# A change to a kernel

A Trainium2 kernel in raw Bass. Each change is traced through the code before it is run; then its result is given, and at the end why.

## The inputs

The reference program's inputs, by name, type and shape:

~~~text
x: float32 [32, 112, 256]
ctx_1024: float32 [32, 375, 256]
L0_attn_norm_w: float32 [256]
L0_attn_norm_b: float32 [256]
L0_attn_qkv_w: float32 [768, 256]
L0_attn_qkv_b: float32 [768]
L0_attn_proj_w: float32 [256, 256]
L0_attn_proj_b: float32 [256]
L0_xattn_w_cq: float32 [256]
L0_xattn_b_cq: float32 []
L0_xattn_w_c: float32 [256]
L0_xattn_b_c: float32 []
L0_xattn_w_q: float32 [256]
L0_xattn_b_q: float32 []
L0_xattn_W_l: float32 [256, 1024]
L0_xattn_b_l: float32 [256]
L0_ffn_gate_w: float32 [8, 256]
L0_ffn_correction_bias: float32 [8]
L0_ffn_Wg: float32 [8, 256, 128]
L0_ffn_Wu: float32 [8, 256, 128]
L0_ffn_Wd: float32 [8, 128, 256]
L0_ffn_Wg_s: float32 [256, 128]
L0_ffn_Wu_s: float32 [256, 128]
L0_ffn_Wd_s: float32 [128, 256]
~~~

## The kernel

This version passes the check below. Parts that the changes do not touch are left out, as marked.

~~~python
from contextlib import ExitStack
import numpy as np
import concourse.bass as bass
from concourse import mybir
F32 = mybir.dt.float32
F32R = mybir.dt.float32r
ALU = mybir.AluOpType
ACT = mybir.ActivationFunctionType
AX = mybir.AxisListType.X
P = 128
STREAMS = 4
LN_EPS = 1e-5
NEXP = 8
EXPERT_SCALE = 2.5
ROUTE_TINY = 1e-20
FFN_TOKENS = 512
FFN_TILES = FFN_TOKENS // P
def is_first(g):
    return isinstance(g, int) and g == 0
def f32(ap):
    return ap.bitcast(F32)
def decoder_layer(nc, x, ctx, ctx_t, norm_w, norm_b, qkv_wt, qk_b, v_b, proj_wt, proj_b, w_cq, b_cq, w_c, b_c,
                  w_q, b_q, wl_t, b_l, gate_t, corr, wg, wu, wd, wg_s, wu_s, wd_s, ident_in, tri8_in,
                  tri4_in, diag_in, out):
    B, L, D = x.shape
    S = ctx.shape[1]
    KB = D // P
    I = wg.shape[2]
    G = STREAMS
    NGRP = B // G
    SB = 125
    NSB = S // SB
    SP_ = S + S % 2
    TOK = G * L
    PAIRS = G // 2
    ATT_SCALE = float(1.0 / np.sqrt(L))
    NT = B * L
    NG2 = NT // FFN_TOKENS
    NE = NEXP + 1
    assert D == 256 and I == P and NSB * SB == S and NG2 * FFN_TOKENS == NT and NG2 % 2 == 1
    x2_dram = nc.dram_tensor("x2_scratch", (NT, D), F32, kind="Internal").ap()
    cw_dram = nc.dram_tensor("cw_scratch", (2, NEXP, FFN_TOKENS), F32, kind="Internal").ap()
    def mm3(pe, dst, a_hi, a_lo, b_hi, b_lo, first, last, **kw):
        pe.matmul(dst, a_lo, b_hi, start=first, stop=False, **kw)
        pe.matmul(dst, a_hi, b_lo, start=False, stop=False, **kw)
        return pe.matmul(dst, a_hi, b_hi, start=False, stop=last, **kw)
    outer = ExitStack()
    with outer:
        bank = [outer.enter_context(nc.psum_tensor(f"bank{n}", [P, 512], F32)) for n in range(8)]
# ... lines 50 to 55 stand in the diff
            def sem(name):
                return c1.enter_context(nc.semaphore(name))
            v_bank = bank[6:8]
            z_bank = bank[4:6]
            m_bank = bank[6]
            ctxf = sb("ctxf", [P, G, NSB, D])
# ... lines 62 to 76 left out
            mhalf, eps, one, mone, pheld = (sb(n, [L, G]) for n in ("mhalf", "eps", "one", "mone", "pheld"))
# ... lines 78 to 92 stand in the diff
            ct = sb("ct", [P, G, KB, L])
# ... lines 94 to 98 left out
            ctx_hi, ctx_lo = sb("ctx_hi", [SB, G, NSB, D], F32R), sb("ctx_lo", [SB, G, NSB, D], F32R)
            ctxt_hi, ctxt_lo = sb("ctxt_hi", [P, G, KB, SP_], F32R), sb("ctxt_lo", [P, G, KB, SP_], F32R)
            smx2, ssum2, sinv2 = sb("smx2", [L, G]), sb("ssum2", [L, G]), sb("sinv2", [L, G])
            m4 = sb("m4", [L, G])
# ... lines 103 to 108 stand in the diff
            x4_hi, x4_lo = cw_hi, cw_lo
            w_in, wpl_in, late_in, x_in = sem("qkv_weights_in"), sem("proj_and_l_weights_in"), sem("constants_in"), sem("x_in")
            cx_in = [sem(f"context{j}_in") for j in range(G)]
# ... lines 112 to 120 left out
            v_mm, v_hi_ok, v_lo_ok = sem("v_product"), sem("v_hi_ready"), sem("v_lo_ready")
            sc_mm, smx_ok, exp_ok, sinv_ok = sem("scores_product"), sem("scores_max"), sem("scores_exp"), sem("scores_inv_sum")
            w_hi_ok, w_lo_ok = sem("probs_hi_ready"), sem("probs_lo_ready")
            g_mm, g_hi_ok, g_lo_ok = sem("probs_proj_product"), sem("probs_proj_hi"), sem("probs_proj_lo")
            ao_mm, x1_ok, st2_ok, mv2_ok = sem("attention_out"), sem("x1_ready"), sem("ln2_stats"), sem("ln2_moments")
# ... lines 126 to 129 left out
            cx_hi_ok, cx_lo_ok = sem("context_hi_ready"), sem("context_lo_ready")
# ... lines 131 to 147 left out
            def _(sp):
# ... lines 149 to 170 left out
                def group(i, last):
                    batch = sp.snap(G * i)
                    if not last:
# ... lines 174 to 176 left out
                        sp.dma_start(xt[:, :, :], x_tiles[:, bass.ds(batch + G, G), :]).then_inc(x_in, 16)
                        for j in range(G):
                            sp.wait_ge(cx_lo_ok, G * i + j + 1)
# ... lines 180 to 183 left out
                    sp.dma_start(x2_tiles[:, bass.ds(batch, G), :], x1[:, :, :]).then_inc(x2_st, 16)
                sp.wait_ge(w_split, QKV_SPLITS)
                sp.wait_ge(bias_mm, 1)
                for j in range(2, G):
# ... lines 188 to 195 stand in the diff
                for k in range(KB):
                    pe.matmul(m_bank[0:L, :], nb_wide[:, k, :], wqkv_f[:, k, 0:2 * D], start=(k == 0), stop=(k == KB - 1))
                for half in range(KB):
# ... lines 199 to 210 left out
                def group(i, last_group):
# ... lines 212 to 226 left out
                    def v_product(half):
                        pe.wait_ge(h_lo_ok, ev[G - 1])
                        n = slice(2 * D + half * P, 2 * D + (half + 1) * P)
                        for k in range(KB):
                            last = mm3(pe, v_bank[half][:, 0:TOK], wqkv_hi[:, k, n], wqkv_lo[:, k, n], h_hi[:, k, :], h_lo[:, k, :],
                                       k == 0, k == KB - 1)
                        last.then_inc(v_mm, 1)
# ... lines 234 to 265 left out
                    def similarity(j):
                        pe.wait_ge(cw_lo_ok, ev[j])
                        pe.wait_ge(c_lo_ok, ev[j])
                        pe.wait_ge(cx_lo_ok, ev[j])
                        for k in range(KB):
                            last = mm3(pe, bank[j][0:L, 0:SP_], cw_hi[:, j, k, :], cw_lo[:, j, k, :], ctxt_hi[:, j, k, :],
                                       ctxt_lo[:, j, k, :], k == 0, k == KB - 1)
                        last.then_inc(s_mm, 1)
# ... lines 274 to 284 stand in the diff
                    probs_proj(1)
# ... lines 286 to 335 left out
                    for j in range(G):
# ... lines 337 to 339 left out
                        for k in range(2 * KB):
                            t = slice(k * L, (k + 1) * L)
                            mm3(pe, z_of(j), op_hi[j][:, t], op_lo[j][:, t], wl_hi[:, KB + k, :], wl_lo[:, KB + k, :], False, False,
                                skip_group_check=True)
                            if j == 0 and k == 0:
# ... lines 345 to 351 stand in the diff
                        for k in range(KB):
                            last = mm3(pe, z_of(j), x4_hi[:, j, k, :], x4_lo[:, j, k, :], wl_hi[:, 3 * KB + k, :],
                                       wl_lo[:, 3 * KB + k, :], False, k == KB - 1, skip_group_check=True)
# ... lines 355 to 363 left out
            def _(act):
# ... lines 365 to 372 left out
                def context_hi(i, j):
                    act.wait_ge(cx_in[j], 32 * (i + 1))
                    act.activation(ctxt_hi[:, j, :, 0:S], ctxtf[:, j, :, :], ACT.Copy)
                    act.activation(ctx_hi[:, j, :, :], ctxf[0:SB, j, :, :], ACT.Copy).then_inc(cx_hi_ok, 1)
# ... lines 377 to 381 left out
                def group(i, last):
# ... lines 383 to 393 left out
                    def probs_high(j):
# ... lines 395 to 398 left out
                        w.then_inc(w_hi_ok, 1)
                    def v_high(half):
                        act.wait_ge(v_mm, KB * i + half + 1)
                        act.activation(v_hi[:, half, :], v_bank[half][:, 0:TOK], ACT.Identity,
                                       bias=v_bias[:, half:half + 1]).then_inc(v_hi_ok, 1)
                    def probs_proj_high(j):
                        act.wait_ge(g_mm, ev[j])
                        act.activation(op_hi[j][:, :], bank[j][:, :], ACT.Copy).then_inc(g_hi_ok, 1)
                    def c_high(j):
                        act.wait_ge(t_c, ev[j])
                        tc = bank[j][:, 0:KB * L].rearrange("p (k t) -> p k t", k=KB)
                        act.activation(ct[:, j, :, :], tc, ACT.Copy).then_inc(ct_ok, 1)
                        act.activation(c_hi[:, j, :, :], tc, ACT.Copy).then_inc(c_hi_ok, 1)
                    def c_weighted_high(j):
# ... lines 413 to 424 stand in the diff
                    exps(2)
                    probs_high(1)
# ... lines 427 to 432 stand in the diff
                    probs_proj_high(3)
# ... lines 434 to 445 left out
                    for j in range(G):
                        act.wait_ge(t_a, ev[j])
                        act.activation(op_hi[j][0:SB, 0:NSB * L], bank[j][0:SB, 0:NSB * L], ACT.Copy).then_inc(a_hi_ok, 1)
                    act.wait_ge(mneg_ok, i + 1)
                    act.activation(mexp[:, :], m_bank[0:G, 0:L], ACT.Exp, bias=mneg[:, :], accum_out=msum[:, :]).then_inc(mexp_ok, 1)
                    for j in range(G):
                        act.wait_ge(c2q_mm, ev[j])
                        act.wait_ge(sinv2_ok, ev[j])
                        act.activation(tmp[j][0:L, 0:D], bank[j][0:L, 0:D], ACT.Copy, scale=sinv2[:, j:j + 1]).then_inc(c2q_ok, 1)
                    for j in range(G):
                        act.wait_ge(t_x, ev[j])
# ... lines 457 to 468 stand in the diff
                act.activation(wl_hi[:, :, :], wl_f[:, :, :], ACT.Copy).then_inc(w2_hi_ok, 1)
                h_high(0)
                for j in range(3):
                    context_hi(0, j)
# ... lines 473 to 476 left out
            def _(pool):
# ... lines 478 to 508 left out
                def group(i, last):
# ... lines 510 to 535 left out
                    for j in range(G):
                        pool.wait_ge(c_ok, ev[j])
                        pool.tensor_tensor(x1[:, j, :], x1[:, j, :], bl_wide[:, :], ALU.add).then_inc(x1b_ok, 1)
                    if not last:
# ... lines 540 to 545 stand in the diff
                context_lo(0, 0)
                context_lo(0, 1)
                with pool.Fori(0, NGRP - 1) as i:
# ... lines 549 to 551 left out
            def _(dve):
                def ln1_moments(g):
# ... lines 554 to 556 left out
                    for j in range(G):
                        dve.bn_stats(st1[:, j, :], xt[:, j, :]).then_inc(st1_ok, 1)
# ... lines 559 to 575 left out
                def group(i, last):
# ... lines 577 to 604 left out
                    def v_low(half):
                        dve.wait_ge(v_hi_ok, KB * i + half + 1)
                        dve.scalar_tensor_tensor(v_lo[:, half, :], v_bank[half][:, 0:TOK], v_bias[:, half:half + 1],
                                                 f32(v_hi[:, half, :]), ALU.add, ALU.subtract).then_inc(v_lo_ok, 1)
                    def probs_proj_low(j):
                        dve.wait_ge(g_hi_ok, ev[j])
                        dve.tensor_tensor(op_lo[j][:, :], bank[j][:, :], f32(op_hi[j][:, :]), ALU.subtract).then_inc(g_lo_ok, 1)
                    def c_low(j):
                        dve.wait_ge(c_hi_ok, ev[j])
                        dve.tensor_tensor(c_lo[:, j, :, :], bank[j][:, 0:KB * L].rearrange("p (k t) -> p k t", k=KB),
                                          f32(c_hi[:, j, :, :]), ALU.subtract).then_inc(c_lo_ok, 1)
                    def c_weighted_low(j):
                        dve.wait_ge(cw_hi_ok, ev[j])
                        dve.tensor_tensor(cw_lo[:, j, :, :], ctw[:, j, :, :], f32(cw_hi[:, j, :, :]), ALU.subtract).then_inc(cw_lo_ok, 1)
                    def qk_biased(j):
                        dve.wait_ge(qk_mm, ev[j])
                        dve.tensor_tensor(tmp[j][0:L, :], bank[j][0:L, :], qk_bias[:, :], ALU.add).then_inc(qk_f_ok, 1)
# ... lines 622 to 628 stand in the diff
                    inv_sum(0)
# ... lines 630 to 635 left out
                    probs_low(1)
# ... lines 637 to 642 stand in the diff
                    probs_proj_low(3)
                    dve.wait_ge(res_ok, G * (i + 1))
                    dve.wait_ge(x2_st, 16 * (i + 1))
# ... lines 646 to 684 left out
                    for j in range(G):
# ... lines 686 to 689 left out
                        dve.tensor_tensor(op_lo[j][0:SB, 0:NSB * L], bank[j][0:SB, 0:NSB * L], f32(op_hi[j][0:SB, 0:NSB * L]),
                                          ALU.subtract).then_inc(a_lo_ok, 1)
# ... lines 692 to 694 left out
                    dve.tensor_scalar(mrow[:, :], mexp[:, :], minv[:, 0:1], None, ALU.mult).then_inc(mrow_ok, 1)
# ... lines 696 to 702 stand in the diff
                            dve.tensor_copy(b4[:, :], m_bank[0:L, P:P + G]).then_inc(b4_ok, 1)
                            dve.wait_ge(b4_ok, i + 1)
                            dve.tensor_tensor(bm[:, :, :], diag[:, :, :], b4[:, :].unsqueeze(2).to_broadcast([L, G, G]),
                                              ALU.mult).then_inc(bm_ok, 1)
                    for j in range(G):
                        dve.wait_ge(x_hi_ok, ev[j])
                        dve.tensor_tensor(op_lo[j][:, 0:2 * KB * L], bank[j][:, 0:2 * KB * L], f32(op_hi[j][:, 0:2 * KB * L]),
                                          ALU.subtract).then_inc(x_lo_ok, 1)
# ... lines 711 to 715 left out
                    dve.wait_ge(q2c_ok, i + 1)
# ... lines 717 to 727 stand in the diff
                        dve.wait_ge(z_mm, PAIRS * i + q + 1)
                        dve.tensor_tensor(x1[:, 2 * q:2 * q + 2, :], z_bank[q][0:L, :].rearrange("p (g d) -> p g d", g=2),
                                          x1[:, 2 * q:2 * q + 2, :], ALU.add).then_inc(x2_ok, 1)
                dve.memset(mhalf[:, :], -0.5).then_inc(consts, 1)
# ... lines 732 to 737 stand in the diff
                dve.wait_ge(x2_ok, PAIRS)
# ... lines 739 to 744 left out
                dve.tensor_scalar(nwq[:, :], nw[:, :], ATT_SCALE, None, ALU.mult).then_inc(nwq_ok, 1)
                dve.wait_ge(nwq_ok, 1)
                parts = [(slice(0, D), nwq), (slice(D, 3 * D), nw)]
                for k in range(KB):
                    for n, scale in parts:
                        dve.tensor_scalar(wqkv_hi[:, k, n], wqkv_f[:, k, n], scale[:, k:k + 1], None, ALU.mult).then_inc(w_split, 1)
# ... lines 751 to 764 left out
                dve.tensor_tensor(wp_lo[:, :, :], wp_f[:, :, :], f32(wp_hi[:, :, :]), ALU.subtract).then_inc(w2_split, 1)
                dve.tensor_tensor(wl_lo[:, :, :], wl_f[:, :, :], f32(wl_hi[:, :, :]), ALU.subtract).then_inc(w2_split, 1)
# ... lines 767 to 771 left out
                group(NGRP - 1, True)
        with ExitStack() as c2:
            def sb(name, shape, dt=F32):
# ... lines 775 to 799 stand in the diff
            gsum, grank, gmask = (sb(n, [P, T, 4]) for n in ("gsum", "grank", "gmask"))
            g_gt, g_eq = sb("g_gt", [P, T, 4, 4]), sb("g_eq", [P, T, 4, 4])
            e_gt, e_eq = sb("e_gt", [P, T, 8, 8]), sb("e_eq", [P, T, 8, 8])
            erank, wsum, winv = sb("erank", [P, T, NEXP]), sb("wsum", [P, T]), sb("winv", [P, T])
            cwt = sb("cwt", [NEXP, FFN_TOKENS])
            cw_wide = [sb(f"cw_wide{p}", [P, NEXP, FFN_TOKENS]) for p in range(2)]
            sg = [sb(f"sg{b}", [P, FFN_TOKENS]) for b in range(2)]
            af = [sb(f"af{b}", [P, FFN_TOKENS]) for b in range(2)]
# ... lines 808 to 832 stand in the diff
                    sp.wait_ge(cwt_ok, g + 1)
# ... lines 834 to 836 left out
                def store(g, p):
# ... lines 838 to 856 stand in the diff
                        store(g - 1, 1 - p)
                        sp.wait_ge(out_st, 16 * g)
                        sp.wait_ge(wk_in, 64)
                    load_x2(g + 1, 1 - p)
# ... lines 861 to 867 stand in the diff
                    group(2 * it + 1, 1, True)
# ... lines 869 to 871 left out
                store(NG2 - 1, 0)
# ... lines 873 to 884 stand in the diff
                        pe.matmul(h_bank[0][0:2 * NEXP, :], gate[:, k, :], h3_lo[p][:, k, :], start=(k == 0), stop=False)
                        last = pe.matmul(h_bank[0][0:2 * NEXP, :], gate[:, k, :], h3_hi[p][:, k, :], start=False, stop=(k == KB - 1))
                    last.then_inc(lg_mm, 1)
                def turn_logits(g):
                    for t in range(T):
                        last = pe.transpose(h_bank[1][:, t * 2 * NEXP:(t + 1) * 2 * NEXP], lgt[:, t * P:(t + 1) * P],
                                            ident[0:2 * NEXP, 0:2 * NEXP])
                    last.then_inc(t_lg, 1)
                def turn_cw(g):
                    pe.wait_ge(route, ROUTE_STEPS * (g + 1))
                    for t in range(T):
                        last = pe.transpose(h_bank[0][0:NEXP, t * P:(t + 1) * P], cw[:, t, :], ident[:, :])
                    last.then_inc(t_cw, 1)
                def gate_up(g, p, n):
# ... lines 899 to 909 stand in the diff
                    e, b = ORDER[n], n % (AHEAD + 1)
                    pe.wait_ge(a_lo_ok, NE * g + n + 1)
                    if n == 0 and not is_first(g):
# ... lines 913 to 930 stand in the diff
# ... lines 931 to 933 left out
                        elif not is_first(g):
                            down(g - 1, NE + n - AHEAD)
                        if n == 2 and not last:
# ... lines 937 to 947 stand in the diff
# ... lines 948 to 950 left out
                for n in range(NE - AHEAD, NE):
# ... lines 952 to 961 stand in the diff
# ... lines 962 to 964 left out
                def copy_cw(g):
                    act.wait_ge(t_cw, g + 1)
                    if not is_first(g):
                        act.wait_ge(cw_st, 16 * g)
                    act.activation(cwt[:, :], h_bank[0][0:NEXP, :], ACT.Copy).then_inc(cwt_ok, 1)
# ... lines 970 to 977 stand in the diff
                    act.activation(sg[b][:, :], g_bank[b][:, :], ACT.Silu).then_inc(sg_ok, 1)
                def act_high(g, p, n):
                    act.wait_ge(af_ok, NE * g + n + 1)
                    act.activation(a_hi[n % (AHEAD + 1)][:, :], af[(p + n) % 2][:, :], ACT.Copy).then_inc(a_hi_ok, 1)
                def group(g, p, last):
# ... lines 983 to 995 stand in the diff
                        if not last:
                            if n == 2:
# ... lines 998 to 1008 stand in the diff
# ... lines 1009 to 1011 left out
# ... lines 1012 to 1024 stand in the diff
                    if n == 1:
                        pool.wait_ge(cw_in, 16 * (g + 1))
# ... lines 1027 to 1065 stand in the diff
                    dve.wait_ge(lg2_ok, g + 1)
                    dve.tensor_tensor(lg[:, :, :], lg2[:, :, 0:NEXP], lg2[:, :, NEXP:2 * NEXP], ALU.add).then_inc(lg_ok, 1)
# ... lines 1068 to 1110 left out
                def product(g, p, n):
                    b = (p + n) % 2
                    dve.wait_ge(gu_mm, 2 * (NE * g + n) + 2)
                    if n == 0:
                        dve.wait_ge(sg_ok, NE * g + 1)
                    else:
                        dve.wait_ge(sgw_ok, NEXP * g + n)
                    dve.tensor_tensor(af[b][:, :], u_bank[b][:, :], sg[b][:, :], ALU.mult).then_inc(af_ok, 1)
                def act_low(g, p, n):
                    b = n % (AHEAD + 1)
                    dve.wait_ge(a_hi_ok, NE * g + n + 1)
                    dve.tensor_tensor(a_lo[b][:, :], af[(p + n) % 2][:, :], f32(a_hi[b][:, :]), ALU.subtract).then_inc(a_lo_ok, 1)
                def finish(g, p, nth):
                    dve.wait_ge(y_mm, g + 1)
                    dve.wait_ge(x2_in[p], 16 * nth)
                    for q in range(2):
                        x2q = x2t[p][:, 2 * q:2 * q + 2, :]
# ... lines 1128 to 1139 stand in the diff
                        product(g, p, n)
                        if n == 1 and not is_first(g):
# ... lines 1142 to 1168 stand in the diff
                split_low(1)
# ... lines 1170 to 1176 left out
def kernel(**inputs):
# ... lines 1178 to 1180 left out
    D = a["x"].shape[2]
# ... lines 1182 to 1203 left out
~~~

## The check

Each version is built for the chip and then run in the instruction-level simulator with its race detector on. The run must end, and the outputs must be finite and agree with the reference within bounds. A version can fail by a data race, a semaphore race, a deadlock, NaN or inf, wrong values, a read of memory that it has not written, or a refusal by the build. The simulator fills memory that was never written with NaN and refuses most reads of bytes that still belong to an earlier tile.

## Change 1, to the kernel above

~~~diff
--- before.py
+++ after.py
@@ -50,6 +50,69 @@
         ident = outer.enter_context(nc.sbuf_tensor("ident", [P, P], F32))
         held = outer.enter_context(nc.sbuf_tensor("held", [P, 1 + STREAMS], F32))
         x2_st = outer.enter_context(nc.semaphore("x2_stored"))
+        def osb(name, shape, dt=F32):
+            return outer.enter_context(nc.sbuf_tensor(name, shape, dt))
+        def osem(name):
+            return outer.enter_context(nc.semaphore(name))
+        T = FFN_TILES
+        assert T == G and FFN_TOKENS >= TOK and KB * TOK >= 2 * KB * I + D
+        h_bank = bank[6:8]
+        x1 = osb("x1", [L, G, D])
+        h3 = osb("h3", [P, T, D])
+        x2n = osb("x2n", [P, T, D])
+        h3_hi0, h3_lo0 = osb("h3_hi0", [P, KB, FFN_TOKENS], F32R), osb("h3_lo0", [P, KB, FFN_TOKENS], F32R)
+        shared_hi, shared_lo = osb("shared_hi", [P, KB * TOK], F32R), osb("shared_lo", [P, KB * TOK], F32R)
+        mhalf2, eps2 = osb("mhalf2", [P, T]), osb("eps2", [P, T])
+        st3, mv3, r3a, r3 = osb("st3", [P, T, 6]), osb("mv3", [P, T, 2]), osb("r3a", [P, T]), osb("r3", [P, T])
+        x2n_in, half_ok = osem("norm_x2_in"), osem("mhalf_set")
+        st3_ok, mv3_ok, r3a_ok, r3_ok, h3_ok = osem("ln3_stats"), osem("ln3_moments"), osem("ln3_var_eps"), osem("ln3_rstd"), osem("h3_ready")
+        t_h3, h3_hi_ok, h3_lo_ok = osem("h3_transposed"), osem("h3_hi_ready"), osem("h3_lo_ready")
+        shared_in, shared_hi_ok, shared_lo_ok = osem("shared_expert_in"), osem("shared_expert_hi"), osem("shared_expert_lo")
+        x2_g = x2_dram.rearrange("(t p) d -> p t d", p=P)
+        GU = 2 * KB * I
+        def gate_up_weights(w):
+            return w[:, 0:GU].rearrange("p (h k n) -> p h k n", h=2, k=KB)
+        def load_norm(sp, g):
+            sp.dma_start(x2n[:, :, :], x2_g[:, bass.ds(T * g, T), :]).then_inc(x2n_in, 16)
+        def turn_h3(pe, g):
+            pe.wait_ge(h3_ok, T * (g + 1))
+            for k in range(KB):
+                for t in range(T):
+                    last = pe.transpose(h_bank[k][:, t * P:(t + 1) * P], h3[:, t, k * P:(k + 1) * P], ident[:, :])
+                last.then_inc(t_h3, 1)
+        def h3_high(act, g, h3_hi):
+            for k in range(KB):
+                act.wait_ge(t_h3, KB * g + k + 1)
+                act.activation(h3_hi[:, k, :], h_bank[k][:, :], ACT.Copy).then_inc(h3_hi_ok, 1)
+        def rstd3(pool, g):
+            pool.wait_ge(mv3_ok, T * (g + 1))
+            if not is_first(g):
+                pool.wait_ge(h3_ok, T * g)
+            pool.tensor_tensor(r3a[:, :], mv3[:, :, 1], eps2[:, :], ALU.add).then_inc(r3a_ok, 1)
+            pool.wait_ge(r3a_ok, g + 1)
+            pool.tensor_tensor(r3[:, :], r3a[:, :], mhalf2[:, :], ALU.pow).then_inc(r3_ok, 1)
+        def moments3(dve, g):
+            dve.wait_ge(x2n_in, 16 * (g + 1))
+            if not is_first(g):
+                dve.wait_ge(r3_ok, g)
+            for t in range(T):
+                dve.bn_stats(st3[:, t, :], x2n[:, t, :]).then_inc(st3_ok, 1)
+            dve.wait_ge(st3_ok, T * (g + 1))
+            dve.tensor_copy(held[:, 0:1], mhalf2[:, 0:1])
+            for t in range(T):
+                dve.bn_aggr(mv3[:, t, :], st3[:, t, :]).then_inc(mv3_ok, 1)
+        def normalise3(dve, g):
+            dve.wait_ge(r3_ok, g + 1)
+            dve.wait_ge(mv3_ok, T * (g + 1))
+            if not is_first(g):
+                dve.wait_ge(t_h3, KB * g)
+            for t in range(T):
+                dve.tensor_scalar(h3[:, t, :], x2n[:, t, :], mv3[:, t, 0:1], r3[:, t:t + 1], ALU.subtract,
+                                  ALU.mult).then_inc(h3_ok, 1)
+        def h3_low(dve, g, h3_hi, h3_lo):
+            for k in range(KB):
+                dve.wait_ge(h3_hi_ok, KB * g + k + 1)
+                dve.tensor_tensor(h3_lo[:, k, :], h_bank[k][:, :], f32(h3_hi[:, k, :]), ALU.subtract).then_inc(h3_lo_ok, 1)
         with ExitStack() as c1:
             def sb(name, shape, dt=F32):
                 return c1.enter_context(nc.sbuf_tensor(name, shape, dt))
@@ -78,15 +141,13 @@
             xt = sb("xt", [L, G, D])
             st1, mv1 = sb("st1", [L, G, 6]), sb("mv1", [L, G, 2])
             ln1 = sb("ln1", [L, 10, G])
-            hh = sb("hh", [L, G, D])
-            res = sb("res", [L, G, D])
-            h_hi, h_lo = sb("h_hi", [P, KB, TOK], F32R), sb("h_lo", [P, KB, TOK], F32R)
-            v_hi, v_lo = sb("v_hi", [P, KB, TOK], F32R), sb("v_lo", [P, KB, TOK], F32R)
+            hh, res = h3[0:L, :, :], x2n[0:L, :, :]
+            h_hi, h_lo = h3_hi0[:, :, 0:TOK], h3_lo0[:, :, 0:TOK]
+            v_hi, v_lo = (v[:, :].rearrange("p (k t) -> p k t", k=KB) for v in (shared_hi, shared_lo))
             op_hi = [sb(f"op_hi{j}", [P, 512], F32R) for j in range(G)]
             op_lo = [sb(f"op_lo{j}", [P, 512], F32R) for j in range(G)]
             tmp = [tmp_all[:, j, :] for j in range(G)]
             smx, ssum, sinv = sb("smx", [P, G, 2]), sb("ssum", [P, G, 2]), sb("sinv", [P, G, 2])
-            x1 = sb("x1", [L, G, D])
             st2, mv2, r2a, r2 = sb("st2", [L, G, 6]), sb("mv2", [L, G, 2]), sb("r2a", [L, G]), sb("r2", [L, G])
             c = sb("c", [L, G, D])
             cwc, rdot = sb("cwc", [L, D]), sb("rdot", [L, G])
@@ -103,6 +164,8 @@
             mneg, msum, minv = sb("mneg", [G, 1]), sb("msum", [G, 1]), sb("minv", [G, 1])
             mexp, mrow = sb("mexp", [G, L]), sb("mrow", [G, L])
             b4 = sb("b4", [L, G])
+            shared_f = ctxf[:, 0, :, :].rearrange("p b d -> p (b d)")
+            assert GU + D == NSB * D
             bm = sb("bm", [L, G, G])
             q2c_row, q2c = sb("q2c_row", [G, D]), sb("q2c", [P, KB, G])
             x4 = ctw
@@ -188,8 +251,14 @@
                     load_context(0, j)
                 with sp.Fori(0, NGRP - 1) as i:
                     group(i, False)
+                sp.wait_ge(cx_lo_ok, G * (NGRP - 1) + 1)
+                for half, w in enumerate((wg_s, wu_s)):
+                    sp.dma_start(gate_up_weights(shared_f)[:, half, :, :], w.rearrange("(k p) n -> p k n", p=P)).then_inc(shared_in, 16)
+                sp.dma_start(shared_f[:, GU:GU + D], wd_s).then_inc(shared_in, 16)
+                sp.wait_ge(x1_ok, G * NGRP)
+                sp.wait_ge(x2_st, 16 * (NGRP - 1))
+                load_norm(sp, 0)
                 group(NGRP - 1, True)
-                sp.wait_ge(x2_st, 16 * (NGRP + 1))
             @block.tensor
             def _(pe):
                 pe.wait_ge(wide, 1)
@@ -274,11 +343,11 @@
                     v_product(0)
                     qk_product(0)
                     qk_product(1)
-                    v_product(1)
                     qk_product(2)
                     qk_product(3)
                     scores(0)
                     scores(1)
+                    v_product(1)
                     scores(2)
                     scores(3)
                     probs_proj(0)
@@ -345,7 +414,9 @@
                                 for h in range(KB):
                                     last = pe.transpose(m_bank[:, h * G:(h + 1) * G], q2c_row[:, h * P:(h + 1) * P], ident[0:G, 0:G])
                                 last.then_inc(t_q, 1)
-                    if not last_group:
+                    if last_group:
+                        turn_h3(pe, 0)
+                    else:
                         turn_h(i + 1)
                     pe.wait_ge(x4_lo_ok, i + 1)
                     for j in range(G):
@@ -413,12 +484,11 @@
                         act.wait_ge(ctw_ok, ev[j])
                         act.activation(cw_hi[:, j, :, :], ctw[:, j, :, :], ACT.Copy).then_inc(cw_hi_ok, 1)
                     v_high(0)
+                    context_hi(i, 3)
                     qk_high(0)
-                    v_high(1)
                     qk_high(1)
                     qk_high(2)
                     qk_high(3)
-                    context_hi(i, 3)
                     exps(0)
                     probs_high(0)
                     exps(1)
@@ -427,6 +497,7 @@
                     exps(3)
                     probs_high(2)
                     probs_high(3)
+                    v_high(1)
                     probs_proj_high(0)
                     probs_proj_high(1)
                     probs_proj_high(2)
@@ -457,12 +528,17 @@
                         act.activation(op_hi[j][:, 0:2 * KB * L], bank[j][:, 0:2 * KB * L], ACT.Copy).then_inc(x_hi_ok, 1)
                         if j % 2 and not last:
                             context_hi(i + 1, j // 2)
+                        if j == 1 and last:
+                            act.wait_ge(shared_in, 48)
+                            act.activation(shared_hi[:, 0:GU + D], shared_f[:, :], ACT.Copy).then_inc(shared_hi_ok, 1)
                     act.wait_ge(x4_ok, i + 1)
                     act.activation(x4_hi[:, :, :, :], x4[:, :, :, :], ACT.Copy).then_inc(x4_hi_ok, 1)
                     if not last:
                         context_hi(i + 1, 2)
                         h_high(i + 1)
                         residual(i + 1)
+                    else:
+                        h3_high(act, 0, h3_hi0)
                 residual(0)
                 act.wait_ge(wpl_in, 32)
                 act.activation(wp_hi[:, :, :], wp_f[:, :, :], ACT.Copy)
@@ -540,6 +616,8 @@
                         ln1_scalars(i + 1)
                         context_lo(i + 1, 0)
                         context_lo(i + 1, 1)
+                    else:
+                        rstd3(pool, 0)
                 pool.wait_ge(consts, 6)
                 ln1_scalars(0)
                 pool.wait_ge(late_in, 16 * LATE_LOADS)
@@ -622,7 +700,6 @@
                     v_low(0)
                     qk_biased(0)
                     qk_biased(1)
-                    v_low(1)
                     qk_biased(2)
                     qk_biased(3)
                     score_max(0)
@@ -637,6 +714,7 @@
                     inv_sum(3)
                     probs_low(2)
                     probs_low(3)
+                    v_low(1)
                     probs_proj_low(0)
                     probs_proj_low(1)
                     probs_proj_low(2)
@@ -696,7 +774,9 @@
                     for j in range(G):
                         dve.wait_ge(c2q_ok, ev[j])
                         dve.tensor_tensor(tmp[j][0:L, D:2 * D], tmp[j][0:L, 0:D], c[:, j, :], ALU.mult).then_inc(x3_ok, 1)
-                        if j == 0 and not last:
+                        if j == 0 and last:
+                            moments3(dve, 0)
+                        elif j == 0:
                             ln1_moments(i + 1)
                         if j == 1:
                             dve.wait_ge(t_b, i + 1)
@@ -717,11 +797,17 @@
                     for k in range(KB):
                         w = dve.tensor_tensor(x4[:, :, k, :], ct[:, :, k, :], q2c[:, k, :].unsqueeze(2).to_broadcast([P, G, L]), ALU.mult)
                     w.then_inc(x4_ok, 1)
-                    if not last:
+                    if last:
+                        normalise3(dve, 0)
+                    else:
                         normalise_h(i + 1)
                     dve.wait_ge(x4_hi_ok, i + 1)
                     dve.tensor_tensor(x4_lo[:, :, :, :], x4[:, :, :, :], f32(x4_hi[:, :, :, :]), ALU.subtract).then_inc(x4_lo_ok, 1)
-                    if not last:
+                    if last:
+                        h3_low(dve, 0, h3_hi0, h3_lo0)
+                        dve.wait_ge(shared_hi_ok, 1)
+                        dve.tensor_tensor(shared_lo[:, 0:GU + D], shared_f[:, :], f32(shared_hi[:, 0:GU + D]), ALU.subtract).then_inc(shared_lo_ok, 1)
+                    else:
                         h_low(i + 1)
                     dve.wait_ge(x1b_ok, G * (i + 1))
                     for q in range(PAIRS):
@@ -732,6 +818,8 @@
                 dve.memset(eps[:, :], LN_EPS).then_inc(consts, 1)
                 dve.memset(one[:, :], 1.0).then_inc(consts, 1)
                 dve.memset(mone[:, :], -1.0).then_inc(consts, 1)
+                dve.memset(mhalf2[:, :], -0.5).then_inc(half_ok, 1)
+                dve.memset(eps2[:, :], LN_EPS).then_inc(half_ok, 1)
                 dve.memset(held[:, 0:1], 0.0).then_inc(x2_st, 16)
                 dve.wait_ge(x2_st, 16)
                 dve.memset(held[:, 0:1], 0.0).then_inc(x2_ok, PAIRS)
@@ -775,25 +863,19 @@
                 return c2.enter_context(nc.sbuf_tensor(name, shape, dt))
             def sem(name):
                 return c2.enter_context(nc.semaphore(name))
-            T = FFN_TILES
-            g_bank, u_bank, y_bank, h_bank = bank[0:2], bank[2:4], bank[4:6], bank[6:8]
+            g_bank, u_bank, y_bank = bank[0:2], bank[2:4], bank[4:6]
             ORDER = [NEXP] + list(range(NEXP))
             AHEAD = 2
-            wgu_f = sb("wgu_f", [P, NE, 2, KB, I])
-            wd_f = sb("wd_f", [P, NE, D])
-            wgu_hi, wgu_lo = sb("wgu_hi", [P, NE, 2, KB, I], F32R), sb("wgu_lo", [P, NE, 2, KB, I], F32R)
-            wd_hi, wd_lo = sb("wd_hi", [P, NE, D], F32R), sb("wd_lo", [P, NE, D], F32R)
+            w_f = [sb(f"w_f{e}", [P, GU + D]) for e in range(NEXP)]
+            w_hi = [sb(f"w_hi{e}", [P, GU + D], F32R) for e in range(NEXP)] + [shared_hi]
+            w_lo = [sb(f"w_lo{e}", [P, GU + D], F32R) for e in range(NEXP)] + [shared_lo]
             gate_f = sb("gate_f", [P, KB, NEXP])
             gate = sb("gate", [P, KB, 2 * NEXP], F32R)
             corr_w = sb("corr_w", [P, NEXP])
             tri8, tri4 = sb("tri8", [P, 8, 8]), sb("tri4", [P, 4, 4])
-            mhalf2, eps2 = sb("mhalf2", [P, T]), sb("eps2", [P, T])
-            x2n = sb("x2n", [P, T, D])
             x2t = [sb(f"x2t{p}", [P, T, D]) for p in range(2)]
-            st3, mv3, r3a, r3 = sb("st3", [P, T, 6]), sb("mv3", [P, T, 2]), sb("r3a", [P, T]), sb("r3", [P, T])
-            h3 = sb("h3", [P, T, D])
-            h3_hi = [sb(f"h3_hi{p}", [P, KB, FFN_TOKENS], F32R) for p in range(2)]
-            h3_lo = [sb(f"h3_lo{p}", [P, KB, FFN_TOKENS], F32R) for p in range(2)]
+            h3_hi = [h3_hi0, sb("h3_hi1", [P, KB, FFN_TOKENS], F32R)]
+            h3_lo = [h3_lo0, sb("h3_lo1", [P, KB, FFN_TOKENS], F32R)]
             lgt = sb("lgt", [2 * NEXP, FFN_TOKENS])
             lg2 = sb("lg2", [P, T, 2 * NEXP])
             lg, den, score, scorec, choice, wsel, cw = (sb(n, [P, T, NEXP]) for n in ("lg", "den", "score", "scorec", "choice", "wsel", "cw"))
@@ -808,25 +890,20 @@
             a_hi = [sb(f"a_hi{b}", [P, FFN_TOKENS], F32R) for b in range(AHEAD + 1)]
             a_lo = [sb(f"a_lo{b}", [P, FFN_TOKENS], F32R) for b in range(AHEAD + 1)]
             wk_in = sem("routing_constants_in")
-            wx_in = [sem(f"expert{e}_in") for e in range(NE)]
-            x2n_in, x2_in = sem("norm_x2_in"), [sem(f"x2_{p}_in") for p in range(2)]
+            wx_in = [sem(f"expert{e}_in") for e in range(NEXP)]
+            x2_in = [sem(f"x2_{p}_in") for p in range(2)]
             out_st = sem("out_stored")
-            w_hi_ok, w_lo_ok, gate_hi_ok, gate_ok, half_ok = sem("expert_hi"), sem("expert_lo"), sem("gate_hi"), sem("gate_ready"), sem("mhalf_set")
-            st3_ok, mv3_ok, r3a_ok, r3_ok, h3_ok = sem("ln3_stats"), sem("ln3_moments"), sem("ln3_var_eps"), sem("ln3_rstd"), sem("h3_ready")
-            t_h3, h3_hi_ok, h3_lo_ok = sem("h3_transposed"), sem("h3_hi_ready"), sem("h3_lo_ready")
+            w_hi_ok, w_lo_ok, gate_hi_ok, gate_ok = sem("expert_hi"), sem("expert_lo"), sem("gate_hi"), sem("gate_ready")
             lg_mm, lgt_ok, t_lg, lg2_ok, lg_ok, eneg_ok = sem("logits_product"), sem("logits_copied"), sem("logits_transposed"), sem("logits_halves"), sem("logits_ready"), sem("logits_exp")
             route = sem("routing_step")
             t_cw, cwt_ok, cw_st, cw_in = sem("cw_transposed"), sem("cw_copied"), sem("cw_stored"), sem("cw_in")
             gu_mm, sg_ok, sgw_ok, af_ok, a_hi_ok, a_lo_ok = sem("gate_up_product"), sem("silu_ready"), sem("silu_weighted"), sem("act_ready"), sem("act_hi"), sem("act_lo")
             y_mm, out_ok = sem("down_product"), sem("out_ready")
-            x2_g = x2_dram.rearrange("(t p) d -> p t d", p=P)
             out_g = out.rearrange("b l d -> (b l) d").rearrange("(t p) d -> p t d", p=P)
             ROUTE_STEPS = 23
             block = c2.enter_context(nc.Block())
             @block.sync
             def _(sp):
-                def load_norm(g):
-                    sp.dma_start(x2n[:, :, :], x2_g[:, bass.ds(T * g, T), :]).then_inc(x2n_in, 16)
                 def load_x2(g, p):
                     sp.dma_start(x2t[p][:, :, :], x2_g[:, bass.ds(T * g, T), :]).then_inc(x2_in[p], 16)
                 def spread_cw(g, p):
@@ -838,19 +915,17 @@
                     sp.wait_ge(out_ok, 2 * (g + 1))
                     sp.wait_ge(wk_in, 64)
                     sp.dma_start(out_g[:, bass.ds(T * g, T), :], x2t[p][:, :, :]).then_inc(out_st, 16)
-                load_norm(0)
                 sp.dma_start(corr_w[:, :], corr.partition_broadcast(P)).then_inc(wk_in, 16)
                 sp.dma_start(tri8[:, :, :], tri8_in.partition_broadcast(P)).then_inc(wk_in, 16)
                 sp.dma_start(tri4[:, :, :], tri4_in.partition_broadcast(P)).then_inc(wk_in, 16)
                 sp.dma_start(gate_f[:, :, :], gate_t.rearrange("(k p) n -> p k n", p=P)).then_inc(wk_in, 16)
-                for e in ORDER:
-                    for half, (w, ws) in enumerate(((wg, wg_s), (wu, wu_s))):
-                        src = ws if e == NEXP else w[e]
-                        sp.dma_start(wgu_f[:, e, half, :, :], src.rearrange("(k p) n -> p k n", p=P)).then_inc(wx_in[e], 16)
-                    sp.dma_start(wd_f[:, e, :], wd_s if e == NEXP else wd[e]).then_inc(wx_in[e], 16)
+                for e in range(NEXP):
+                    for half, w in enumerate((wg, wu)):
+                        sp.dma_start(gate_up_weights(w_f[e])[:, half, :, :], w[e].rearrange("(k p) n -> p k n", p=P)).then_inc(wx_in[e], 16)
+                    sp.dma_start(w_f[e][:, GU:GU + D], wd[e]).then_inc(wx_in[e], 16)
+                sp.wait_ge(x2_st, 16 * (NGRP + 1))
                 load_x2(0, 0)
-                sp.wait_ge(h3_ok, T)
-                load_norm(1)
+                load_norm(sp, 1)
                 spread_cw(0, 0)
                 def group(g, p, more):
                     if not is_first(g):
@@ -861,7 +936,7 @@
                     if more:
                         sp.wait_ge(h3_ok, T * (g + 2))
                         sp.wait_ge(wk_in, 64)
-                        load_norm(g + 2)
+                        load_norm(sp, g + 2)
                     spread_cw(g + 1, 1 - p)
                 group(0, 0, True)
                 with sp.Fori(0, NG2 // 2 - 1) as it:
@@ -873,12 +948,6 @@
                 sp.wait_ge(out_st, 16 * NG2)
             @block.tensor
             def _(pe):
-                def turn_h3(g):
-                    pe.wait_ge(h3_ok, T * (g + 1))
-                    for k in range(KB):
-                        for t in range(T):
-                            last = pe.transpose(h_bank[k][:, t * P:(t + 1) * P], h3[:, t, k * P:(k + 1) * P], ident[:, :])
-                        last.then_inc(t_h3, 1)
                 def logits(g, p):
                     pe.wait_ge(h3_lo_ok, KB * (g + 1))
                     for k in range(KB):
@@ -899,11 +968,11 @@
                     e, b = ORDER[n], (p + n) % 2
                     if n >= 2 or not is_first(g):
                         pe.wait_ge(af_ok, NE * g + n - 1)
-                    if is_first(g):
-                        pe.wait_ge(w_lo_ok, n + 1)
+                    if is_first(g) and n:
+                        pe.wait_ge(w_lo_ok, n)
                     for half, dst in enumerate((g_bank[b], u_bank[b])):
                         for k in range(KB):
-                            last = mm3(pe, dst[:, :], wgu_hi[:, e, half, k, :], wgu_lo[:, e, half, k, :], h3_hi[p][:, k, :],
+                            last = mm3(pe, dst[:, :], gate_up_weights(w_hi[e])[:, half, k, :], gate_up_weights(w_lo[e])[:, half, k, :], h3_hi[p][:, k, :],
                                        h3_lo[p][:, k, :], k == 0, k == KB - 1)
                         last.then_inc(gu_mm, 1)
                 def down(g, n):
@@ -913,18 +982,22 @@
                         pe.wait_ge(out_ok, 2 * g)
                     for t in range(T):
                         s = slice(t * P, (t + 1) * P)
-                        last = mm3(pe, y_bank[t // 2][:, (t % 2) * D:(t % 2 + 1) * D], a_hi[b][:, s], a_lo[b][:, s], wd_hi[:, e, :],
-                                   wd_lo[:, e, :], n == 0 and t % 2 == 0, n == NE - 1, skip_group_check=True)
+                        last = mm3(pe, y_bank[t // 2][:, (t % 2) * D:(t % 2 + 1) * D], a_hi[b][:, s], a_lo[b][:, s], w_hi[e][:, GU:GU + D],
+                                   w_lo[e][:, GU:GU + D], n == 0 and t % 2 == 0, n == NE - 1, skip_group_check=True)
                     if n == NE - 1:
                         last.then_inc(y_mm, 1)
                 def group(g, p, last):
                     for n in range(NE):
                         gate_up(g, p, n)
                         if n == 0 and is_first(g):
+                            pe.wait_ge(lgt_ok, 1)
+                            turn_logits(0)
+                        if n == 1 and is_first(g):
                             turn_cw(0)
+                            pe.wait_ge(cwt_ok, 1)
                         if not last:
                             if n == 1:
-                                turn_h3(g + 1)
+                                turn_h3(pe, g + 1)
                             if n == 3:
                                 pe.wait_ge(lgt_ok, g + 2)
                             if n == 7:
@@ -937,11 +1010,8 @@
                             logits(g + 1, 1 - p)
                         if n == 3 and not last:
                             turn_logits(g + 1)
-                turn_h3(0)
                 pe.wait_ge(gate_ok, 1)
                 logits(0, 0)
-                pe.wait_ge(lgt_ok, 1)
-                turn_logits(0)
                 group(0, 0, False)
                 with pe.Fori(0, NG2 // 2 - 1) as it:
                     group(2 * it + 1, 1, False)
@@ -952,10 +1022,6 @@
                     down(NG2 - 1, n)
             @block.scalar
             def _(act):
-                def h3_high(g, p):
-                    for k in range(KB):
-                        act.wait_ge(t_h3, KB * g + k + 1)
-                        act.activation(h3_hi[p][:, k, :], h_bank[k][:, :], ACT.Copy).then_inc(h3_hi_ok, 1)
                 def copy_logits(g):
                     act.wait_ge(lg_mm, g + 1)
                     act.activation(lgt[:, :], h_bank[0][0:2 * NEXP, :], ACT.Copy).then_inc(lgt_ok, 1)
@@ -970,8 +1036,7 @@
                 def split_high(n):
                     e = ORDER[n]
                     act.wait_ge(wx_in[e], 48)
-                    act.activation(wgu_hi[:, e, :, :, :], wgu_f[:, e, :, :, :], ACT.Copy)
-                    act.activation(wd_hi[:, e, :], wd_f[:, e, :], ACT.Copy).then_inc(w_hi_ok, 1)
+                    act.activation(w_hi[e][:, :], w_f[e][:, :], ACT.Copy).then_inc(w_hi_ok, 1)
                 def expert(g, p, n):
                     b = (p + n) % 2
                     act.wait_ge(gu_mm, 2 * (NE * g + n) + 1)
@@ -983,13 +1048,13 @@
                     for n in range(NE):
                         expert(g, p, n)
                         if is_first(g):
-                            if n == 0:
+                            if n == 1:
                                 copy_cw(0)
                             if n + 3 < NE:
                                 split_high(n + 3)
                         if not last:
                             if n == 1:
-                                h3_high(g + 1, 1 - p)
+                                h3_high(act, g + 1, h3_hi[1 - p])
                             if n == 7:
                                 copy_cw(g + 1)
                         act_high(g, p, n)
@@ -998,11 +1063,9 @@
                                 copy_logits(g + 1)
                             if n == 3:
                                 exp_logits(g + 1)
-                split_high(0)
-                h3_high(0, 0)
-                split_high(1)
                 copy_logits(0)
                 exp_logits(0)
+                split_high(1)
                 split_high(2)
                 group(0, 0, False)
                 with act.Fori(0, NG2 // 2 - 1) as it:
@@ -1012,13 +1075,6 @@
                 group(NG2 - 1, 0, True)
             @block.gpsimd
             def _(pool):
-                def rstd(g):
-                    pool.wait_ge(mv3_ok, T * (g + 1))
-                    if not is_first(g):
-                        pool.wait_ge(h3_ok, T * g)
-                    pool.tensor_tensor(r3a[:, :], mv3[:, :, 1], eps2[:, :], ALU.add).then_inc(r3a_ok, 1)
-                    pool.wait_ge(r3a_ok, g + 1)
-                    pool.tensor_tensor(r3[:, :], r3a[:, :], mhalf2[:, :], ALU.pow).then_inc(r3_ok, 1)
                 def expert(g, p, n):
                     b = (p + n) % 2
                     pool.wait_ge(sg_ok, NE * g + n + 1)
@@ -1027,39 +1083,15 @@
                     pool.tensor_tensor(sg[b][:, :], sg[b][:, :], cw_wide[p][:, ORDER[n], :], ALU.mult).then_inc(sgw_ok, 1)
                 def group(g, p, last):
                     if not last:
-                        rstd(g + 1)
+                        rstd3(pool, g + 1)
                     for n in range(1, NE):
                         expert(g, p, n)
-                pool.wait_ge(half_ok, 2)
-                rstd(0)
                 with pool.Fori(0, NG2 // 2) as it:
                     group(2 * it, 0, False)
                     group(2 * it + 1, 1, False)
                 group(NG2 - 1, 0, True)
             @block.vector
             def _(dve):
-                def moments(g):
-                    dve.wait_ge(x2n_in, 16 * (g + 1))
-                    if not is_first(g):
-                        dve.wait_ge(r3_ok, g)
-                    for t in range(T):
-                        dve.bn_stats(st3[:, t, :], x2n[:, t, :]).then_inc(st3_ok, 1)
-                    dve.wait_ge(st3_ok, T * (g + 1))
-                    dve.tensor_copy(held[:, 0:1], mhalf2[:, 0:1])
-                    for t in range(T):
-                        dve.bn_aggr(mv3[:, t, :], st3[:, t, :]).then_inc(mv3_ok, 1)
-                def normalise(g):
-                    dve.wait_ge(r3_ok, g + 1)
-                    dve.wait_ge(mv3_ok, T * (g + 1))
-                    if not is_first(g):
-                        dve.wait_ge(t_h3, KB * g)
-                    for t in range(T):
-                        dve.tensor_scalar(h3[:, t, :], x2n[:, t, :], mv3[:, t, 0:1], r3[:, t:t + 1], ALU.subtract,
-                                          ALU.mult).then_inc(h3_ok, 1)
-                def h3_low(g, p):
-                    for k in range(KB):
-                        dve.wait_ge(h3_hi_ok, KB * g + k + 1)
-                        dve.tensor_tensor(h3_lo[p][:, k, :], h_bank[k][:, :], f32(h3_hi[p][:, k, :]), ALU.subtract).then_inc(h3_lo_ok, 1)
                 def sum_logits(g):
                     dve.wait_ge(t_lg, g + 1)
                     dve.tensor_copy(lg2[:, :, :], h_bank[1][:, 0:T * 2 * NEXP].rearrange("p (t n) -> p t n", t=T)).then_inc(lg2_ok, 1)
@@ -1128,12 +1160,11 @@
                         dve.tensor_tensor(x2q, y_bank[q][:, :].rearrange("p (t d) -> p t d", t=2), x2q, ALU.add).then_inc(out_ok, 1)
                 def split_low(n):
                     e = ORDER[n]
-                    dve.wait_ge(w_hi_ok, n + 1)
-                    dve.tensor_tensor(wgu_lo[:, e, :, :, :], wgu_f[:, e, :, :, :], f32(wgu_hi[:, e, :, :, :]), ALU.subtract)
-                    dve.tensor_tensor(wd_lo[:, e, :], wd_f[:, e, :], f32(wd_hi[:, e, :]), ALU.subtract).then_inc(w_lo_ok, 1)
+                    dve.wait_ge(w_hi_ok, n)
+                    dve.tensor_tensor(w_lo[e][:, :], w_f[e][:, :], f32(w_hi[e][:, :]), ALU.subtract).then_inc(w_lo_ok, 1)
                 def group(g, p, nth, last):
                     if not last:
-                        moments(g + 1)
+                        moments3(dve, g + 1)
                     for n in range(NE):
                         if is_first(g) and n + 2 < NE:
                             split_low(n + 2)
@@ -1142,27 +1173,20 @@
                             finish(g - 1, 1 - p, nth)
                         if not last:
                             if n == 1:
-                                h3_low(g + 1, 1 - p)
+                                h3_low(dve, g + 1, h3_hi[1 - p], h3_lo[1 - p])
                             if n == 4:
                                 route_groups(g + 1)
                         act_low(g, p, n)
                         if n == 0 and not last:
-                            normalise(g + 1)
+                            normalise3(dve, g + 1)
                         if n == 3 and not last:
                             sum_logits(g + 1)
                         if n == 5 and not last:
                             route_experts(g + 1)
-                dve.memset(mhalf2[:, :], -0.5).then_inc(half_ok, 1)
-                dve.memset(eps2[:, :], LN_EPS).then_inc(half_ok, 1)
-                dve.wait_ge(half_ok, 2)
-                moments(0)
                 dve.wait_ge(wk_in, 64)
                 dve.tensor_copy(gate[:, :, 0:NEXP], gate_f[:, :, :]).then_inc(gate_hi_ok, 1)
                 dve.wait_ge(gate_hi_ok, 1)
                 dve.tensor_tensor(gate[:, :, NEXP:2 * NEXP], gate_f[:, :, :], f32(gate[:, :, 0:NEXP]), ALU.subtract).then_inc(gate_ok, 1)
-                normalise(0)
-                split_low(0)
-                h3_low(0, 0)
                 sum_logits(0)
                 route_groups(0)
                 route_experts(0)
~~~

### Trace

1. Hunks in order.
- Outer scope: x1, h3, x2n, h3_hi0/lo0, shared_hi/lo, LN3 scalars, their semaphores and the LN3 helpers move out of c2; h_bank is banks 6 and 7.
- c1 aliases: hh on h3, res on x2n, h_hi/h_lo on h3_hi0/h3_lo0, v_hi/v_lo on shared_hi/lo, shared_f on ctxf[:, 0].
- SP: shared-expert loads and load_norm(0) before the last group; the final x2_st wait leaves c1.
- PE, ACT, DVE: v half 1 goes later; context_hi(i, 3) goes earlier; LN3 of token group 0 runs in the last attention group.
- c2: weights per expert in w_f/w_hi/w_lo, eight of them; split counts fall by one; turn_logits(0) and turn_cw(0) move to n=0 and n=1; the prologue shrinks.

2. Shapes. GU = 2*2*128 = 512, GU + D = 768 = NSB*D, so NSB = 3. v needs KB*TOK >= 768, hence TOK >= 384. `shared_f[:, 0:GU]` splits into h, k, n as 2, 2, 128, and three DMAs give `shared_in` 48, which ACT awaits. `w_f[e]` gets three too, and 48 is awaited. Closed.

3. Space. In c2, weights fall from 3*27648 to 3*24576 bytes; shared_hi/lo and x1 now stay. With x2t, x2n, h3, h3_hi/lo, cw_wide, sg, af, a_hi/lo and the small tensors the sum is near 175 KiB, under the 208 KiB or so that the Trainium skill calls usable in SBUF. In c1, h3_hi0/lo0 each add up to 4*KB*(512-TOK) bytes, at most 1 KiB, plus the small scalars; the c1 total cannot be formed.

4. Is ctxf[:, 0] free when the shared weights land? SP waits `cx_lo_ok, G * (NGRP - 1) + 1`, the count after context 0 of the last group is split low. That split follows context_hi of the same slot. SP's reloads use the form `G * i + j + 1`, and the last group issues no context load. Closed.

5. load_norm(0) overwrites x2n, which is res. `sp.wait_ge(x1_ok, G * NGRP)` precedes it. The x1_ok increments are left out; the wait fits one per stream. The DVE waits res_ok before forming x1, and residual runs only for groups up to NGRP-1, so the last reads of res are done.

6. Are DRAM rows 0..511 stored by then? x2_st starts at 16 from the memset; store i brings 16*(i+2). DVE waits `x2_st, 16 * (i + 1)` before x1 of group i, so x1_ok of the last group implies stores through NGRP-2 have landed. The SP value 16*(NGRP-1) is lower. TOK >= 384 puts 512 rows in groups 0 and 1. The stores are serialised by that DVE wait, so the shared-semaphore warning about two DMAs in flight does not bite.

7. Could SP's new waits block the last group? The contexts and xt of group NGRP-1 are loaded in group(NGRP-2). The last group on SP only stores. moments3 waits x2n_in, which needs x1_ok, formed earlier on DVE. No cycle.

8. The half_ok waits vanish. Who orders mhalf2 and eps2? DVE writes them before `dve.memset(held[:, 0:1], 0.0).then_inc(x2_st, 16)`, then does `dve.wait_ge(x2_st, 16)`. The VectorE queue is strict FIFO as the Trainium skill states; that wait follows a later increment of the same engine, and further semaphore round trips follow. Pool reads them after mv3_ok. Closed.

9. LN3 in the last group. DVE: moments3 at j=0; Pool: rstd3 after the x1 additions, waiting mv3_ok 4; DVE: normalise3 after x4, waiting r3_ok 1; PE: turn_h3 waiting h3_ok 4; ACT: h3_high after x4_hi; DVE: h3_low. PE does turn_h3 before waiting x4_lo_ok, and DVE issues normalise3 before x4_lo. No cycle.

10. Does turn_h3 trample m_bank, which is bank 6? t_q transposes sit there. h3_ok follows `dve.wait_ge(q2c_ok, i + 1)` and the x4 products. ACT's mexp read and DVE's b4 read are earlier links of the same chain. z_bank is banks 4 and 5. Safe.

11. h3 over hh, h3_hi0 over h_hi: the PE products that read h_hi precede turn_h3 on PE, whose matmuls complete in order, and ACT waits t_h3. hh was read by turn_h of the previous trip. Safe.

12. shared_hi over v_hi: ACT first waits t_x of stream 1 in the last group. The attention-output matmuls that read v are earlier on PE. DVE writes shared_lo after shared_hi_ok. Closed by the `t_x` wait.

13. v half 1. PE: scores(0), scores(1), v_product(1) into bank 7, scores(2). ACT reads it after probs_high(3). Would scores(2) or scores(3) use bank 7? The scores lines are left out; probs_proj visibly uses bank[j], j up to 3, and nothing printed puts scores in bank 7. v_low(1) precedes probs_proj_low(0) on DVE, so the attention output is still behind it. ACT's v_high(1) waits only for PE work already issued.

14. context_hi(i, 3) now follows v_high(0), which waits v_mm of group i, behind all PE reads of ctx_hi in group i-1. Its load is issued in SP's previous group (or before the loop for group 0). No cycle.

15. Across to c2. The last store may be in flight; it reads x1, now outer. `sp.wait_ge(x2_st, 16 * (NGRP + 1))` precedes load_x2(0, 0) and load_norm(1). The h3_ok wait before load_norm(1) is gone; the last store waited for x2_ok, raised by DVE after normalise3 on the same queue, so x2n is free.

16. gate_up(0, 0, 0) has no w_lo wait. PE waited gate_ok, raised by DVE after shared_lo, which itself waited shared_hi_ok. Ordered. Counts: split_high(1) raises w_hi_ok to 1, split_low(n) waits n, gate_up n waits n. n=8: ACT splits it at trip 5, DVE at trip 6. Consistent.

17. Token group 0 in c2. PE: logits, gate_up 0, turn_logits, gate_up 1, turn_cw, `pe.wait_ge(cwt_ok, 1)`, turn_h3(1). ACT: copy_logits, exp_logits, splits 1 and 2, expert 0, split 3, act_high 0, expert 1, copy_cw, split 4, h3_high(1). DVE: gate, sum_logits, routes, split_low(1), moments3(1), split_low(2), product 0, act_low 0, normalise3(1). Route needs t_lg, given after gate_up 0, which needs no split. turn_cw needs the route, finished before DVE's group. h3_ok 8 needs act_high 0, before ACT's copy_cw. cw_in for Pool at n=1 follows cwt_ok through SP. It flows.

18. Bank 6 in that stretch: logits read by ACT (lgt_ok), then turn_cw, then cwt_ok, then turn_h3. Bank 7: turn_logits after h3_low(0) (h3_lo_ok), read by sum_logits before h3_ok 8. Ordered.

19. Weighing. No fault is found on the printed lines. The riskiest new access is load_norm(0) into x2n over res, closed by `sp.wait_ge(x1_ok, G * NGRP)`; the removed half_ok waits come next. Residual doubt lies with the c1 space total and the unseen scores banks. The forecast is a pass.

Verdict before the run: it passes the check (chance of passing: 83 in 100).

### Result

The version passed the check.

## Why change 1 passed

A near version failed with a data race:

~~~text
PsumBankConflict: PSUM bank conflict (core 0): Activation READ(bank6) and the earlier PE WRITE(bank6) both use PSUM bank 6, partitions 0-31, and nothing orders them: the earlier instruction is PE instruction #2774 and engine Activation is only synchronized with PE instructions through #2770.
Prior Instruction I-2342 :  PE Matmult out=[dt.float32@bank6_set+384:[[512, 128], [1, 128]]] in=[dt.float32@ident_set:[[128, 128], [1, 128]], dt.float32@h3_set+768:[[1024, 128], [1, 128]]] start_tensor_calc=True stop_tensor_calc=True is_transpose=True tile_size=(128, 128) tile_position=(0, 0)  update:S[h3_transposed]++1
[cut]
~~~

From that version to this one:

~~~diff
--- before.py
+++ after.py
@@ -995,4 +995,5 @@
                         if n == 1 and is_first(g):
                             turn_cw(0)
+                            pe.wait_ge(cwt_ok, 1)
                         if not last:
                             if n == 1:
~~~

The easiest place to break is bank 6 in the first trips of token group 0. `turn_cw(0)` writes `h_bank[0]`; ACT reads it in `copy_cw(0)`; `turn_h3(pe, 1)` then overwrites the same bank.

In the passing kernel `copy_cw(0)` stood at n == 0, ahead of `act_high(0)`. `act_low(0)` waits for that, and `normalise(1)` follows it, so the `h3_ok` wait in `turn_h3` also covered the read. The change moves `copy_cw(0)` to `if n == 1:`, after `act_high(0)`. `h3_ok` can now reach 8 with the read still outstanding. `pe.wait_ge(cwt_ok, 1)` restores the order.

The near version lacks only that line. Its message names the PE transpose from `h3_set+768` to `bank6_set+384`, which increments `h3_transposed`: the fourth transpose (t = 3, k = 0). The Activation read is synchronised through #2770, four before #2774. That fits the last transpose of `turn_cw(0)`, so the read is likely `copy_cw(0)`, which waits `t_cw`; the message does not name that read.

The deciding rule, that two engines' accesses to one PSUM bank and quadrant need an order, comes from the message and the Trainium skill's PSUM page. The skill says such an overlap raises an error on the chip; the near version there is not run.

The trace in hindsight. Step 18 decided it: bank 6 goes "turn_cw, then cwt_ok, then turn_h3". Step 17 holds its other half, that `h3_ok` 8 needs `act_high(0)`, which precedes `copy_cw`; it did not say that this makes the wait indispensable. Step 19 ranked `load_norm(0)` riskier than bank 6, while the near run failed on bank 6.

Step 1 is wrong on a point that decides nothing: it has `x1` and shared_hi/lo move out of c2, but the diff takes `x1` out of c1, and shared_hi/lo are new arrays. No printed line contradicts any other step. Recounted: 768 columns per expert, 27648 to 24576 bytes per weight array, `w_hi_ok` n for expert n, `x2_st` 16*NGRP after store NGRP-2.

Steps 3, 4, 5, 13 and 15 rest partly on left-out lines: the c1 total, the context_lo body, the x1_ok increments, the scores banks and the store's x2_ok wait. The pass settles these doubts for build and simulator only.

To carry over. When a PSUM read moves later on its engine, check whether the wait that let the bank's next writer start was ordered after that read only through its old place; if so, the writer must be ordered after the read anew, for example by a wait on the read's own semaphore.
